# Prefetch of the first two expert row blocks: paired early gathers into two row buffers, with reordered list scatters and reworked waits on the Pool, Scalar and Vector queues

A Trainium2 kernel in raw Bass, reviewed for correctness before it was run.

## The reference

~~~python
import numpy as np
import jax
import jax.numpy as jnp
def _softmax(x, axis=-1):
    return jax.nn.softmax(x, axis=axis)
def _gelu(x):
    return jax.nn.gelu(x, approximate=True)
def _silu(x):
    return jax.nn.silu(x)
def _sigmoid(x):
    return jax.nn.sigmoid(x)
def _layernorm(x, axis=-1, eps=1e-05):
    m = jnp.mean(x, axis=axis, keepdims=True)
    v = jnp.var(x, axis=axis, keepdims=True)
    return (x - m) / jnp.sqrt(v + eps)
def _scatter_add(tgt, idx, src, axis=0):
    return tgt.at[idx].add(src)
def _segment_sum(src, seg, n):
    return jax.ops.segment_sum(src, seg, n)
kernel_name = 'mk_flamingo_gated_d1_seqx_r4_21e41c'
def setup_inputs(seed: int=0):
    np.random.seed(seed)
    _w = jnp.asarray
    def _rec_inputs():
        import jax
        import jax.numpy as jnp
        _rk = jax.random.key(seed)
        x = -0.0005207 + 1.001 * jax.random.normal(jax.random.fold_in(_rk, 1), (8, 256, 512), jnp.float32)
        _lenS = 256 - jax.random.randint(jax.random.fold_in(_rk, 7), (8,), 0, max(1, 256 // 4) + 1, jnp.int32)
        _lenS2 = 256 - jax.random.randint(jax.random.fold_in(_rk, 8), (8,), 0, max(1, 256 // 4) + 1, jnp.int32)
        _ctx_2048P = jax.random.normal(jax.random.fold_in(_rk, 11), (8, 16, 512), jnp.float32)
        _ctx_2048c = jax.random.dirichlet(jax.random.fold_in(_rk, 511), 0.3 * jnp.ones((16,), jnp.float32), (8, 256))
        _ctx_2048t = jnp.einsum('bsk,bkd->bsd', _ctx_2048c, _ctx_2048P)
        _ctx_2048t = _ctx_2048t * jax.lax.rsqrt(jnp.mean(jnp.square(_ctx_2048t)) + 1e-12) * 0.953939
        ctx_2048 = -0.000514642 + 1.00011 * (_ctx_2048t + 0.3 * jax.random.normal(jax.random.fold_in(_rk, 611), (8, 256, 512), jnp.float32))
        _g = jax.random.normal(jax.random.fold_in(_rk, 9001), (2, 1), jnp.float32)
        _g = jnp.sign(_g) * jnp.maximum(jnp.abs(_g), 1.0) + (_g == 0) * 1.0
        g_xattn = _g[0]
        g_ffn = _g[1]
        return (x, ctx_2048, g_xattn, g_ffn)
    x, ctx_2048, g_xattn, g_ffn = _rec_inputs()
    def _L0_xattn_setup():
        import jax, jax.numpy as jnp
        import numpy as np
        from math import sqrt
        key = jax.random.key(seed)
        kq, kk, kv = jax.random.split(key, 3)
        B, D, N = (8, 128, 512)
        Q = jax.random.normal(kq, (B, D, N), dtype=jnp.float32)
        K = jax.random.normal(kk, (B, D, N), dtype=jnp.float32)
        V = jax.random.normal(kv, (B, D, N), dtype=jnp.float32)
        return {'Q': Q, 'K': K, 'V': V}
    _L0_xattn_all = _L0_xattn_setup()
    _L0_xattn_in = {k: v for k, v in _L0_xattn_all.items() if k in ()}
    del _L0_xattn_all
    def _L0_ffn_setup():
        import jax, jax.numpy as jnp
        import numpy as np
        ALPHA = 1.702
        LIMIT = 7.0
        EPS = 1e-05
        TOP_K = 4
        key = jax.random.key(seed)
        ks = jax.random.split(key, 8)
        B, S, H, I, E = (2, 128, 512, 512, 16)
        return {'x': jax.random.normal(ks[0], (B, S, H), jnp.float32), 'norm_w': jnp.ones((H,), jnp.float32), 'gate_w': jax.random.normal(ks[1], (E, H), jnp.float32) * 0.02, 'gate_b': jax.random.normal(ks[2], (E,), jnp.float32) * 0.02, 'w1': jax.random.normal(ks[3], (E, 2 * I, H), jnp.float32) * 0.02, 'b1': jax.random.normal(ks[4], (E, 2 * I), jnp.float32) * 0.02, 'w2': jax.random.normal(ks[5], (E, H, I), jnp.float32) * 0.02, 'b2': jax.random.normal(ks[6], (E, H), jnp.float32) * 0.02}
    _L0_ffn_all = _L0_ffn_setup()
    _L0_ffn_in = {k: v for k, v in _L0_ffn_all.items() if k in ('norm_w', 'gate_w', 'gate_b', 'w1', 'b1', 'w2', 'b2')}
    del _L0_ffn_all
    return {'x': x, 'ctx_2048': ctx_2048, 'g_xattn': g_xattn, 'g_ffn': g_ffn, 'L0_ffn_norm_w': _L0_ffn_in['norm_w'], 'L0_ffn_gate_w': _L0_ffn_in['gate_w'], 'L0_ffn_gate_b': _L0_ffn_in['gate_b'], 'L0_ffn_w1': _L0_ffn_in['w1'], 'L0_ffn_b1': _L0_ffn_in['b1'], 'L0_ffn_w2': _L0_ffn_in['w2'], 'L0_ffn_b2': _L0_ffn_in['b2']}
def reference(x, ctx_2048, g_xattn, g_ffn, L0_ffn_norm_w, L0_ffn_gate_w, L0_ffn_gate_b, L0_ffn_w1, L0_ffn_b1, L0_ffn_w2, L0_ffn_b2):
    import jax
    import jax.numpy as jnp
    def _L0_xattn_ref(Q, K, V):
        import jax, jax.numpy as jnp
        import numpy as np
        from math import sqrt
        dk = Q.shape[1]
        x = jnp.einsum('bdn,bdm->bnm', Q, K) / sqrt(dk)
        score = jax.nn.sigmoid(x)
        out = jnp.einsum('bvn,bnm->bvm', V, score)
        return out
    def _L0_ffn_ref(x, norm_w, gate_w, gate_b, w1, b1, w2, b2):
        import jax, jax.numpy as jnp
        import numpy as np
        ALPHA = 1.702
        LIMIT = 7.0
        EPS = 1e-05
        TOP_K = 4
        B, S, H = x.shape
        M = B * S
        E = gate_w.shape[0]
        xf = x.reshape(M, H)
        t = xf * jax.lax.rsqrt(jnp.mean(xf * xf, axis=-1, keepdims=True) + EPS) * norm_w
        logits = t @ gate_w.T + gate_b
        vals, idx = jax.lax.top_k(logits, TOP_K)
        gates_k = jax.nn.softmax(vals, axis=-1)
        G = jnp.zeros((M, E), x.dtype).at[jnp.arange(M)[:, None], idx].set(gates_k)
        h = jnp.einsum('mh,eoh->emo', t, w1) + b1[:, None, :]
        a = jnp.minimum(h[..., ::2], LIMIT)
        b = jnp.clip(h[..., 1::2], -LIMIT, LIMIT)
        act = a * jax.nn.sigmoid(ALPHA * a) * (b + 1.0)
        y = jnp.einsum('emi,edi->emd', act, w2) + b2[:, None, :]
        delta = jnp.einsum('me,emd->md', G, y)
        return x + delta.reshape(B, S, H)
    x = x + jnp.tanh(g_xattn[0]) * _L0_xattn_ref(_layernorm(x, axis=-1), ctx_2048, ctx_2048)
    x = x + jnp.tanh(g_ffn[0]) * _L0_ffn_ref(_layernorm(x, axis=-1), L0_ffn_norm_w, L0_ffn_gate_w, L0_ffn_gate_b, L0_ffn_w1, L0_ffn_b1, L0_ffn_w2, L0_ffn_b2)
    return x
_drawn_inputs = setup_inputs
def setup_inputs(seed=0):
    import zlib
    import numpy as np
    out = dict(_drawn_inputs(seed))
    spreads = {'L0_ffn_norm_w': (1.0, 0.6)}
    factors = {'L0_ffn_gate_w': 8.0,
     'L0_ffn_gate_b': 8.0,
     'L0_ffn_w1': 8.0,
     'L0_ffn_b1': 8.0,
     'L0_ffn_w2': 8.0,
     'L0_ffn_b2': 64.0}
    for name, (base, spread) in spreads.items():
        noise = np.random.default_rng([zlib.crc32(name.encode()), seed]).standard_normal(out[name].shape)
        drawn = base * np.exp(spread * noise) if base else spread * noise
        out[name] = jnp.asarray(drawn.astype(out[name].dtype))
    for name, factor in factors.items():
        out[name] = (out[name] * factor).astype(out[name].dtype)
    return out
~~~

## The kernel before

This version passed the check below.

Parts that the change does not touch are left out, as marked.

~~~python
from contextlib import ExitStack
import concourse.bass as bass
from concourse import mybir
ALU = mybir.AluOpType
ACT = mybir.ActivationFunctionType
AX = mybir.AxisListType
F32 = mybir.dt.float32
F32R = mybir.dt.float32r
I32 = mybir.dt.int32
U32 = mybir.dt.uint32
P = 128
TOPK = 4
LIMIT = 7.0
ALPHA = 1.702
EPS = 1e-5
DMA = 16
PIECE = 512
def gated_attention_moe(nc, x, ctx_k, ctx_v, gates_in, norm_w, gate_wt, gate_b, w_cat, b_cat, out):
    T, H = x.shape
    B = ctx_v.shape[0]
    S = T // B
    E = gate_b.shape[0]
    I = H
    J = S // P
    KT = H // P
    WCOLS = w_cat.shape[2]
    W1COLS = KT * 2 * I
    NP1 = W1COLS // PIECE
    NPW = WCOLS // PIECE
    SHARE = NPW // 3
    PER_LOAD = 2
    LOADS = NPW // PER_LOAD
    BPE = T // P
    CAP = E * BPE
    MAXB = T * TOPK // P + E
    MAXG = MAXB + 5
    PAIRS = J * TOPK
    t_rows = nc.dram_tensor("t_rows", [T + P, H], F32, kind="Internal").ap()
    list_rows = nc.dram_tensor("list_rows", [P * CAP, 2], F32, kind="Internal").ap()
    with ExitStack() as ctx:
        def sb(name, shape, dt=F32, stack=ctx):
            return stack.enter_context(nc.sbuf_tensor(name, shape, dt))
        def sem(name):
            return ctx.enter_context(nc.semaphore(name))
        ident = sb("ident", [P, P])
        ident_r = sb("ident_r", [P, P], F32R)
        upper = sb("upper", [P, P])
        upper_r = sb("upper_r", [P, P], F32R)
        ones = sb("ones", [P, P])
        ones_r = sb("ones_r", [P, P], F32R)
        gate_in_sb = sb("gate_in_sb", [P, 2])
        tanh_g = sb("tanh_g", [P, 2])
        minus_tanh = sb("minus_tanh", [P, 2])
        norm_w_bc = sb("norm_w_bc", [P, H])
        gate_b_bc = sb("gate_b_bc", [P, E])
        gate_wt_sb = sb("gate_wt_sb", [P, KT, E])
        iota_e = sb("iota_e", [P, E])
        iota_i = sb("iota_i", [P, MAXG], I32)
        iota_g = sb("iota_g", [P, MAXG])
        tok_i = sb("tok_i", [P, PAIRS], I32)
        pad_i = sb("pad_i", [P, 1], I32)
        zeros = sb("zeros", [P, H])
        lists = sb("lists", [P, CAP + 3, 2])
        last_block = sb("last_block", [P, E], I32)
        block_col = sb("block_col", [P, MAXG], I32)
        raw = sb("raw", [P, WCOLS])
        w_hi = [sb("w_hi_even", [P, WCOLS], F32R), None]
        w_lo = [sb("w_lo_even", [P, WCOLS], F32R), None]
        bias = sb("bias", [P, 2, 3 * H])
        first_list = sb("first_list", [P, 2, 2])
        first_i = sb("first_i", [P, 1], I32)
        gather_idx = sb("gather_idx", [P, 1], U32)
        add_idx = sb("add_idx", [P, 1], U32)
        add_gate = sb("add_gate", [P, 1])
        xg = sb("xg", [P, H])
        xs_hi = sb("xs_hi", [P, H], F32R)
        xs_lo = sb("xs_lo", [P, H], F32R)
        xt_hi = sb("xt_hi", [P, KT, P], F32R)
        xt_lo = sb("xt_lo", [P, KT, P], F32R)
        up_a = sb("up_a", [P, I])
        up_m = sb("up_m", [P, I])
        up_b = sb("up_b", [P, I])
        up_s = sb("up_s", [P, I])
        up_u = sb("up_u", [P, I])
        hid = sb("hid", [P, I])
        hid_hi = sb("hid_hi", [P, I], F32R)
        hid_lo = sb("hid_lo", [P, I], F32R)
        ht_hi = sb("ht_hi", [P, KT, P], F32R)
        ht_lo = sb("ht_lo", [P, KT, P], F32R)
        y_sb = sb("y_sb", [P, H])
        y_out = sb("y_out", [P, H])
        a = ExitStack()
        x_sb = sb("x_sb", [P, 4, J, H], F32, a)
        k_sb = sb("k_sb", [P, J, H], F32, a)
        v_sb = sb("v_sb", [P, KT, S], F32, a)
        q = sb("q", [P, J, H], F32, a)
        score = sb("score", [P, KT, H], F32, a)
        x1 = sb("x1", [P, J, H], F32, a)
        z = sb("z", [P, J, H], F32, a)
        base = sb("base", [P, J, H], F32, a)
        t_sb = sb("t_sb", [P, J, H], F32, a)
        t_t = sb("t_t", [P, J, KT, P], F32, a)
        stats = sb("stats", [P, 2, J, 6], F32, a)
        mv = sb("mv", [P, 2, J, 2], F32, a)
# ... lines 105 to 112 left out
        top = sb("top", [P, J, 8], F32, a)
        top_i = sb("top_i", [P, J, 8], U32, a)
        top_f = sb("top_f", [P, J, TOPK], F32, a)
        diff = sb("diff", [P, J, TOPK], F32, a)
# ... lines 117 to 142 left out
        ps = [ctx.enter_context(nc.psum_tensor(f"bank{i}", [P, 512], F32)) for i in range(8)]
# ... lines 144 to 160 left out
        vec = sem("vec")
        pool_own = sem("pool_own")
        norm_ready, z_ready = sem("norm_ready"), sem("z_ready")
        radicand_ready, root_ready, q_ready = sem("radicand_ready"), sem("root_ready"), sem("q_ready")
# ... lines 165 to 168 left out
        base_ready, t_ready = sem("base_ready"), sem("t_ready")
        base_out, t_out = sem("base_out"), sem("t_out")
        tt_mm, tt_ready = sem("tt_mm"), sem("tt_ready")
        logit_mm, diff_ready, sig_ready = sem("logit_mm"), sem("diff_ready"), sem("sig_ready")
        logit_read = sem("logit_read")
        chosen_ready, rank_mm, entry_ready = sem("chosen_ready"), sem("rank_mm"), sem("entry_ready")
        carry_ready = sem("carry_ready")
        list_out, list_in = sem("list_out"), sem("list_in")
        first_in, first_ready = sem("first_in"), sem("first_ready")
        count_mm, table_ready = sem("count_mm"), sem("table_ready")
        pool_gate = sem("pool_gate")
        raw_in = [sem(f"raw_in{k}") for k in range(LOADS)]
        bias_in = sem("bias_in")
        hi_ready, lo_ready = sem("hi_ready"), sem("lo_ready")
        gathered = sem("gathered")
        xs_hi_ready, xs_lo_ready = sem("xs_hi_ready"), sem("xs_lo_ready")
        xt_mm, xt_ready = sem("xt_mm"), sem("xt_ready")
        a_mm, b_mm, a_read, b_read = sem("a_mm"), sem("b_mm"), sem("a_read"), sem("b_read")
        m_ready, sg_ready, hid_ready = sem("m_ready"), sem("sg_ready"), sem("hid_ready")
        hid_hi_ready, hid_lo_ready = sem("hid_hi_ready"), sem("hid_lo_ready")
        ht_mm, ht_ready = sem("ht_mm"), sem("ht_ready")
        y_mm, y_ready, yo_ready = sem("y_mm"), sem("y_ready"), sem("yo_ready")
        add_args, added = sem("add_args"), sem("added")
        x_v = x.rearrange("(b j p) h -> b p j h", j=J, p=P)
        k_v = ctx_k.rearrange("(b j p) h -> b p j h", j=J, p=P)
        v_v = ctx_v.rearrange("b (n p) s -> b p n s", p=P)
        out_v = out[0:T, :].rearrange("(b j p) h -> b p j h", j=J, p=P)
        t_v = t_rows[0:T, :].rearrange("(b j p) h -> b p j h", j=J, p=P)
        def wait_past(eng, s, value):
            if not isinstance(value, int) or value > 0:
                eng.wait_ge(s, value)
        def entries_of(b):
            own = isinstance(b, int) and b == B - 1
            return places[own], entries[own]
        def at(view, b):
            return view[bass.ds(b, 1)].squeeze(0) if not isinstance(b, int) else view[b]
        def over_experts(eng, block, alone=None):
            def more(e, parity, nth, start, end):
                with eng.If(start < end):
                    if alone is None or nth == 3:
                        with eng.Fori(start, end) as before:
                            block(e, parity, before + 1, before, 3)
                    else:
                        block(e, parity, start + 1, start, nth)
                        more(e, parity, nth + 1, start + 1, end)
                if alone is not None and nth < 3:
                    with eng.If(end <= start):
                        alone(e, parity, nth)
            def expert(e, parity):
                before = eng.value_load(last_block[0:1, bass.ds(e - 1, 1)], min_val=0, max_val=MAXB)
                end = eng.value_load(last_block[0:1, bass.ds(e, 1)], min_val=0, max_val=MAXB)
                block(e, parity, before + 1, before, 0)
                more(e, parity, 1, before + 1, end)
            block(0, 0, 0, None, 0)
            eng.wait_ge(table_ready, 1)
            end = eng.value_load(last_block[0:1, 0:1], min_val=0, max_val=MAXB)
            more(0, 0, 1, 0, end)
            with eng.Fori(1, E - 1, 2) as e:
                expert(e, 1)
                expert(e + 1, 0)
            expert(E - 1, (E - 1) % 2)
            return eng.value_load(last_block[0:1, E - 1:E], min_val=0, max_val=MAXB)
        block_ = ctx.enter_context(nc.Block())
        @block_.sync
        def _(sp):
            def load_raw(e, parts):
                for k in parts:
                    c = slice(k * PER_LOAD * PIECE, (k + 1) * PER_LOAD * PIECE)
                    sp.dma_start(raw[:, c], w_cat[bass.ds(e, 1), :, c].squeeze(0)).then_inc(raw_in[k], DMA)
            def load_bias(e, parity):
                sp.dma_start(bias[:, parity, :], b_cat[bass.ds(e, 1), :].squeeze(0).partition_broadcast(P)
                             ).then_inc(bias_in, DMA)
            sp.dma_start(x_sb[:, 0], at(x_v, 0)).then_inc(x_in, DMA)
# ... lines 242 to 248 left out
            def load_x(b):
                sp.wait_ge(x_in, DMA * b)
                sp.dma_start(x_sb[:, bass.ds(b % 4, 1)].squeeze(1), at(x_v, b)).then_inc(x_in, DMA)
            def load_k(b):
                sp.wait_ge(s_mm[KT - 1], b)
# ... lines 254 to 257 left out
            def stores(b):
                sp.wait_ge(t_ready, J * (b + 1))
                sp.dma_start(at(t_v, b), t_sb[:]).then_inc(t_out, DMA)
                sp.wait_ge(base_ready, b + 1)
                sp.dma_start(at(out_v, b), base[:]).then_inc(base_out, DMA)
# ... lines 263 to 267 left out
            sp.wait_ge(dve_const, 1)
            sp.dma_start(t_rows[T:T + P, :], zeros[:]).then_inc(spare_out, DMA)
            sp.dma_start(out[T:T + P, :], zeros[:]).then_inc(spare_out, DMA)
            load_k(1)
            load_v(1)
            with sp.Fori(1, B - 3) as b:
                load_k(b + 1)
                stores(b - 1)
# ... lines 276 to 283 left out
            sp.wait_ge(list_out, DMA * PAIRS * (B - 2))
            sp.dma_start(first_list[:], list_rows.rearrange("(p c) w -> p c w", p=P)[:, 0:2, :]
                         ).then_inc(first_in, DMA)
            stores(B - 2)
            stores(B - 1)
            sp.wait_ge(list_out, DMA * PAIRS * B)
            sp.dma_start(lists[:, 0:CAP, :], list_rows.rearrange("(p c) w -> p c w", p=P)).then_inc(list_in, DMA)
            sp.wait_ge(table_ready, 1)
            load_bias(1, 1)
            for k in range(LOADS):
                sp.wait_ge(gathered, (2 if k < 2 else 3) * DMA)
                sp.wait_ge(hi_ready, (k + 1) * PER_LOAD)
                sp.wait_ge(lo_ready, (k + 1) * PER_LOAD)
# ... lines 297 to 305 left out
            raw_loads(0)
            with sp.Fori(1, E - 3, 2) as e:
                for k, parity in ((0, 1), (1, 0)):
                    sp.sem_inc(sp_gate, 1)
                    before = sp.value_load(last_block[0:1, bass.ds(e + k - 1, 1)], min_val=0, max_val=MAXB)
                    expert_loads(e + k, parity, before)
                    raw_loads(e + k)
# ... lines 313 to 315 left out
                if e + 2 < E:
                    raw_loads(e)
        @block_.gpsimd
        def _(pool):
            pool.memset(ident[:], 0.0).then_inc(pool_const, 1)
            pool.memset(upper[:], 1.0).then_inc(pool_const, 1)
            pool.wait_ge(pool_const, 2)
            pool.affine_select(out=ident[:], in_=ident[:], compare_op=ALU.not_equal, fill=1.0, base=0,
                               pattern=[[-1, P]], channel_multiplier=1).then_inc(ident_ready, 1)
            pool.affine_select(out=upper[:], in_=upper[:], compare_op=ALU.is_gt, fill=0.0, base=0,
                               pattern=[[1, P]], channel_multiplier=-1)
            pool.iota(iota_i[:], pattern=[[1, MAXG]], base=0, channel_multiplier=0)
            pool.iota(tok_i[:], pattern=[[P, J], [0, TOPK]], base=0, channel_multiplier=1)
            pool.iota(pad_i[:], pattern=[[0, 1]], base=T, channel_multiplier=1).then_inc(pool_const, 1)
            def scatter_entries(b):
                pool.wait_ge(entry_ready, b + 1)
                pool.sem_inc(pool_gate, 1)
                place, entry = entries_of(b)
                for j in range(J):
                    for k in range(TOPK):
                        pool.indirect_dma_start(
                            out=list_rows, out_offset=bass.IndirectOffsetOnAxis(
                                ap=place[:, j, k:k + 1].bitcast(U32), axis=0),
                            in_=entry[:, j, k, :], in_offset=None).then_inc(list_out, DMA)
            pool.wait_ge(pads_out, DMA)
            scatter_entries(0)
            with pool.Fori(1, B - 2) as b:
                scatter_entries(b)
            pool.wait_ge(first_in, DMA)
            scatter_entries(B - 2)
            def column(g):
                return pool.value_load(block_col[0:1, bass.ds(g, 1)], min_val=0, max_val=CAP + 2)
            def gather(g, source=None):
                if source is None:
                    c = column(g)
                    source = lists[:, bass.ds(c, 1), 0]
                wait_past(pool, gathered, DMA * g)
                pool.sem_inc(pool_gate, 1)
                pool.tensor_copy(gather_idx[:], source).then_inc(pool_own, 1)
                wait_past(pool, xs_hi_ready, g)
                wait_past(pool, xs_lo_ready, g)
                pool.wait_ge(pool_own, g + 1)
                pool.sem_inc(pool_gate, 1)
                pool.indirect_dma_start(
                    out=xg[:], out_offset=None, in_=t_rows,
                    in_offset=bass.IndirectOffsetOnAxis(ap=gather_idx[:], axis=0)).then_inc(gathered, DMA)
            def add_rows(g):
                c = column(g)
                pool.wait_ge(added, DMA * (g + 1))
                pool.sem_inc(pool_gate, 1)
                pool.tensor_copy(add_idx[:], lists[:, bass.ds(c, 1), 0])
                pool.tensor_copy(add_gate[:], lists[:, bass.ds(c, 1), 1]).then_inc(add_args, 1)
                pool.wait_ge(add_args, g + 1)
                pool.wait_ge(yo_ready, g + 2)
                pool.sem_inc(pool_gate, 1)
                pool.indirect_dma_start(
                    out=out, out_offset=bass.IndirectOffsetOnAxis(ap=add_idx[:], axis=0),
                    in_=y_out[:], in_offset=None, compute_op=ALU.add).then_inc(added, DMA)
            pool.wait_ge(t_out, DMA * B)
            pool.wait_ge(spare_out, 2 * DMA)
            pool.wait_ge(first_ready, 1)
            tokens = pool.value_load(first_i[0:1, 0:1], min_val=0, max_val=T)
            with pool.If(tokens >= 2 * P):
                gather(0, first_list[:, 0:1, 0])
            scatter_entries(B - 1)
            with pool.If(tokens >= 2 * P):
                gather(1, first_list[:, 1:2, 0])
            pool.wait_ge(base_out, DMA * B)
            pool.tensor_copy(add_idx[:], pad_i[:]).then_inc(spare_ready, 1)
            pool.wait_ge(spare_ready, 1)
            pool.indirect_dma_start(
                out=out, out_offset=bass.IndirectOffsetOnAxis(ap=add_idx[:], axis=0),
                in_=zeros[:], in_offset=None, compute_op=ALU.add).then_inc(added, DMA)
            pool.wait_ge(list_in, DMA)
            pool.wait_ge(table_ready, 1)
            with pool.If(tokens < 2 * P):
                gather(0)
                gather(1)
            gather(2)
            def block(e, parity, g, before, nth):
                if before is not None:
                    add_rows(before)
                gather(g + 3)
            last = over_experts(pool, block)
            add_rows(last)
            pool.wait_ge(added, DMA * (last + 2))
            pool.wait_ge(gathered, DMA * (last + 4))
        @block_.scalar
        def _(act):
            def split_hi(e, parity, k):
                c = slice(k * PIECE, (k + 1) * PIECE)
                act.wait_ge(raw_in[k // PER_LOAD], DMA * (e + 1))
                act.activation(w_hi[parity][:, c], raw[:, c], ACT.Copy).then_inc(hi_ready, 1)
            def roots(r):
                act.wait_ge(radicand_ready, r + 1)
                act.activation(root[:], radicand[:], ACT.Sqrt).then_inc(root_ready, 1)
            def x_of(b, j):
                if isinstance(b, int):
                    return x_sb[:, b % 4, j, :]
                return x_sb[:, bass.ds(b % 4, 1), j, :].squeeze(1)
            def q_rows(b):
                act.wait_ge(norm_ready, b + 1)
                wait_past(act, s_mm[KT - 1], b)
                for j in range(J):
                    ins = act.activation(q[:, j, :], x_of(b, j), ACT.Identity, scale=inverse[:, 0, j:j + 1],
                                         bias=shift[:, 0, j:j + 1])
# ... lines 422 to 441 left out
            def turned_out(b):
                wait_past(act, logit_mm, b)
                for j in range(J):
                    act.wait_ge(tt_mm, J * b + j + 1)
                    act.activation(t_t[:, j].rearrange("p k t -> p (k t)"), ps_t[j][:], ACT.Copy
                                   ).then_inc(tt_ready, 1)
            def gate_sigmoid(b):
# ... lines 449 to 457 left out
            act.wait_ge(ident_ready, 1)
            act.activation(ident_r[:], ident[:], ACT.Copy).then_inc(ident_r_ready, 1)
            act.wait_ge(pool_const, 3)
            act.activation(upper_r[:], upper[:], ACT.Copy)
            act.wait_ge(dve_const, 1)
            act.activation(ones_r[:], ones[:], ACT.Copy).then_inc(count_const, 1)
            def round_(b, q_row=True, pieces=()):
                sigmoids(b, [0])
                roots(b + 1)
                z_rows(b - 1)
                sigmoids(b, range(1, KT))
                turned_out(b - 1)
                if q_row:
                    q_rows(b + 1)
                base_rows(b - 1)
                for k in pieces:
                    split_hi(0, 0, k)
                gate_sigmoid(b - 1)
            round_(1)
            with act.Fori(2, B - 2) as b:
                round_(b)
            round_(B - 2, pieces=range(NPW // 2))
            round_(B - 1, False, pieces=range(NPW // 2, NPW))
            roots(B + 1)
            z_rows(B - 1)
            turned_out(B - 1)
            base_rows(B - 1)
            gate_sigmoid(B - 1)
            def rows_hi(g):
                act.wait_ge(gathered, DMA * (g + 1))
                wait_past(act, xt_mm, g)
                act.activation(xs_hi[:], xg[:], ACT.Copy).then_inc(xs_hi_ready, 1)
            def rows_turned(g):
                act.wait_ge(xt_mm, g + 1)
                wait_past(act, b_mm, g)
                act.activation(xt_hi[:].rearrange("p k t -> p (k t)"), ps_x_hi, ACT.Copy)
                act.activation(xt_lo[:].rearrange("p k t -> p (k t)"), ps_x_lo, ACT.Copy).then_inc(xt_ready, 1)
            act.sem_inc(ht_ready, 1)
            act.sem_inc(yo_ready, 1)
            rows_hi(0)
            rows_turned(0)
            def hidden_turned(g):
                act.wait_ge(ht_mm, g + 1)
                act.activation(ht_hi[:].rearrange("p k t -> p (k t)"), ps_h_hi, ACT.Copy)
                act.activation(ht_lo[:].rearrange("p k t -> p (k t)"), ps_h_lo, ACT.Copy).then_inc(ht_ready, 1)
            def scale_rows(g):
                act.wait_ge(y_ready, g + 2)
                act.wait_ge(add_args, g + 1)
                act.wait_ge(added, DMA * (g + 1))
                act.activation(y_out[:], y_sb[:], ACT.Copy, scale=add_gate[:, 0:1]).then_inc(yo_ready, 1)
            def split_some(e, parity, nth, first, end):
                if nth < 3 and not (isinstance(e, int) and e == E - 1):
                    for k in range(nth * SHARE + first, nth * SHARE + end):
                        split_hi(e + 1, 1 - parity, k)
            def block(e, parity, g, before, nth):
                if nth == 0 and before is not None:
                    act.wait_ge(b_mm, before + 1)
                early, late = (0, 0) if before is None else (2, SHARE)
                split_some(e, parity, nth, 0, early)
                if before is not None:
                    hidden_turned(before)
                act.wait_ge(m_ready, g + 1)
                act.activation(up_s[:], up_m[:], ACT.Sigmoid, scale=ALPHA).then_inc(sg_ready, 1)
                if before is None:
                    rows_hi(1)
                split_some(e, parity, nth, early, late)
                rows_turned(g + 1)
                act.wait_ge(hid_ready, g + 1)
                act.activation(hid_hi[:], hid[:], ACT.Copy).then_inc(hid_hi_ready, 1)
                rows_hi(g + 2)
                if before is not None:
                    scale_rows(before)
                split_some(e, parity, nth, late, SHARE)
            def alone(e, parity, nth):
                split_some(e, parity, nth, 0, SHARE)
            last = over_experts(act, block, alone)
            hidden_turned(last)
            scale_rows(last)
        @block_.vector
        def _(dve):
            class Own:
                def __init__(self):
                    self.base, self.k = 0, 0
                def next_round(self, base):
                    self.base, self.k = base, 0
            own = Own()
            def link(ins, gate=False):
                own.k += 1
                ins.then_inc(vec, 1)
                dve.wait_ge(vec, own.base + own.k)
                if gate:
                    dve.sem_inc(dve_gate, 1)
            dve.memset(ones[:], 1.0)
# ... lines 551 to 557 left out
            dve.tensor_copy(pads[:, :, 0], pad_i[:].broadcast_to([P, CAP])).then_inc(pads_ready, 1)
            dve.memset(lists[:, CAP:CAP + 3, :], 0.0)
            link(dve.tensor_copy(col_g[:, 0:1], pad_i[:]))
            link(dve.tensor_copy(lists[:, CAP:CAP + 3, 0], col_g[:, 0:1].broadcast_to([P, 3])))
            def x_of(b, j):
                if isinstance(b, int):
                    return x_sb[:, b % 4, j, :]
                return x_sb[:, bass.ds(b % 4, 1), j, :].squeeze(1)
            def norm_stats(which, src):
                for j in range(J):
# ... lines 568 to 580 left out
            def inverses(r, only_q=False):
                dve.wait_ge(root_ready, r + 1)
                link(dve.reciprocal(inverse[:], root[:]))
                wait_past(dve, q_ready, min(r, B) if isinstance(r, int) else r)
                dve.scalar_tensor_tensor(out=shift[:], in0=mv[:, :, :, 0], scalar=-1.0, in1=inverse[:, 0:2, :],
                                         op0=ALU.mult, op1=ALU.mult).then_inc(norm_ready, 1)
                if only_q:
                    return
                wait_past(dve, base_ready, r - 2)
                dve.tensor_scalar(base_scale[:], inverse[:, 1, :], tanh_g[:, 1:2], 1.0, ALU.mult, ALU.add)
# ... lines 591 to 605 left out
            def token_rows(b):
                wait_past(dve, t_out, DMA * b)
                wait_past(dve, tt_mm, J * b)
                for j in range(J):
# ... lines 610 to 612 left out
            def choose(b):
# ... lines 614 to 620 left out
                dve.tensor_tensor(diff[:], top[:, :, 0:TOPK], top[:, :, 0:1].broadcast_to([P, J, TOPK]),
                                  ALU.subtract).then_inc(diff_ready, 1)
                for j in range(J):
                    ins = dve.max_index(top_i[:, j, :], top[:, j, :], logits[:, j, :])
                link(ins)
                link(dve.tensor_copy(top_f[:], top_i[:, :, 0:TOPK]))
                link(dve.tensor_tensor(hot[:], iota_e[:].unsqueeze(1).unsqueeze(1).broadcast_to([P, J, TOPK, E]),
                                       top_f[:].unsqueeze(3).broadcast_to([P, J, TOPK, E]), ALU.is_equal))
                with nc.allow_low_precision(reason="zeros and ones are exact"):
                    dve.tensor_reduce(chosen[:], hot[:].rearrange("p j k e -> p j e k"), AX.X, ALU.add
                                      ).then_inc(chosen_ready, 1)
            def weigh(b):
# ... lines 633 to 638 left out
                place, entry = entries_of(b)
                if entry is entries[0]:
                    wait_past(dve, list_out, DMA * PAIRS * b)
                dve.scalar_tensor_tensor(out=entry[:, :, :, 1], in0=ex[:], scalar=tanh_g[:, 1:2],
# ... lines 643 to 667 left out
            def split_lo(e, parity, k):
                c = slice(k * PIECE, (k + 1) * PIECE)
                dve.wait_ge(hi_ready, NPW * e + k + 1)
                dve.tensor_tensor(w_lo[parity][:, c], raw[:, c], w_hi[parity][:, c].bitcast(F32), ALU.subtract
                                  ).then_inc(lo_ready, 1)
            link(dve.memset(mv[:], 1.0))
# ... lines 674 to 692 left out
                    q_stats(b + 2)
                for k in pieces:
                    split_lo(0, 0, k)
                choose(b - 1)
            round_(1, enters=False)
            start = own.base + own.k
            links = 28
            round_(2)
            with dve.Fori(3, B - 2) as b:
                own.next_round(dve.snap(b * links + (start - 2 * links)))
                round_(b)
                assert own.k == links, own.k
            own.next_round(start + (B - 4) * links)
            round_(B - 2, False, pieces=range(NPW // 2))
            round_(B - 1, False, pieces=range(NPW // 2, NPW))
            attended(B - 1)
            radicands()
            weigh(B - 2)
            inverses(B + 1)
            token_rows(B - 1)
            dve.wait_ge(rank_mm, B - 1)
            dve.tensor_copy(first_i[:], ps_r[:, J * E:J * E + 1]).then_inc(first_ready, 1)
            enter(B - 2)
            choose(B - 1)
            weigh(B - 1)
            enter(B - 1)
            def rows_lo(g):
                dve.wait_ge(xs_hi_ready, g + 1)
                dve.tensor_tensor(xs_lo[:], xg[:], xs_hi[:].bitcast(F32), ALU.subtract).then_inc(xs_lo_ready, 1)
            rows_lo(0)
            dve.wait_ge(count_mm, 1)
            link(dve.tensor_scalar(n_f[:], ps_r[:, 0:E], float(P - 1), None, ALU.add))
            link(dve.tensor_copy(n_i[:], n_f[:]))
            link(dve.tensor_scalar(n_i[:], n_i[:], P.bit_length() - 1, None, ALU.logical_shift_right))
            link(dve.tensor_copy(n_f[:], n_i[:]))
            link(dve.tensor_scalar(n_f[:], n_f[:], 1.0, None, ALU.max))
            link(dve.tensor_tensor_scan(n_end[:], ones[:, 0:E], n_f[:], 0.0, ALU.mult, ALU.add))
            link(dve.tensor_scalar(skip[:], n_end[:], -1.0, None, ALU.add))
            dve.tensor_copy(last_block[:], skip[:])
            link(dve.tensor_scalar(n_f[:], n_f[:], -1.0, float(BPE), ALU.mult, ALU.add))
            link(dve.tensor_tensor(passed[:], iota_g[:].unsqueeze(2).broadcast_to([P, MAXG, E]),
                                   n_end[:].unsqueeze(1).broadcast_to([P, MAXG, E]), ALU.is_ge))
            link(dve.tensor_tensor(passed[:], passed[:], n_f[:].unsqueeze(1).broadcast_to([P, MAXG, E]), ALU.mult))
            link(dve.tensor_reduce(col_g[:], passed[:, :, 0:E - 1], AX.X, ALU.add))
            link(dve.tensor_tensor(col_g[:], col_g[:], iota_g[:], ALU.add))
            dve.tensor_copy(block_col[:], col_g[:]).then_inc(table_ready, 1)
            start_b = own.base + own.k
            links_b = 3
            dve.sem_inc(y_ready, 1)
            def out_rows(g, parity):
                dve.wait_ge(y_mm, g + 1)
                dve.wait_ge(yo_ready, g + 1)
                dve.tensor_tensor(y_sb[:], ps_y[:], bias[:, parity, 2 * I:], ALU.add).then_inc(y_ready, 1)
            def split_some(e, parity, nth, first, end):
                if nth < 3 and not (isinstance(e, int) and e == E - 1):
                    for k in range(nth * SHARE + first, nth * SHARE + end):
                        split_lo(e + 1, 1 - parity, k)
            def block(e, parity, g, before, nth):
                own.next_round(start_b if before is None else dve.snap(g * links_b + start_b))
                if nth == 0:
                    dve.wait_ge(bias_in, DMA * (e + 1))
                dve.wait_ge(a_mm, g + 1)
                link(dve.tensor_tensor(up_a[:], ps_a[:], bias[:, parity, 0:I], ALU.add))
                dve.tensor_scalar(up_m[:], up_a[:], LIMIT, None, ALU.min).then_inc(m_ready, 1)
                early = 0 if before is None else SHARE - 1
                split_some(e, parity, nth, 0, early)
                if before is None:
                    rows_lo(1)
                dve.wait_ge(b_mm, g + 1)
                link(dve.tensor_tensor(up_b[:], ps_b[:], bias[:, parity, I:2 * I], ALU.add))
                link(dve.tensor_scalar(up_b[:], up_b[:], LIMIT, -LIMIT, ALU.min, ALU.max))
                dve.scalar_tensor_tensor(out=up_u[:], in0=up_b[:], scalar=1.0, in1=up_m[:],
                                         op0=ALU.add, op1=ALU.mult).then_inc(b_read, 1)
                dve.wait_ge(sg_ready, g + 1)
                dve.wait_ge(b_read, g + 1)
                dve.tensor_tensor(hid[:], up_u[:], up_s[:], ALU.mult).then_inc(hid_ready, 1)
                if before is not None:
                    out_rows(before, 1 - parity if nth == 0 else parity)
                dve.wait_ge(hid_hi_ready, g + 1)
                dve.tensor_tensor(hid_lo[:], hid[:], hid_hi[:].bitcast(F32), ALU.subtract).then_inc(hid_lo_ready, 1)
                rows_lo(g + 2)
                split_some(e, parity, nth, early, SHARE)
            def alone(e, parity, nth):
                split_some(e, parity, nth, 0, SHARE)
            last = over_experts(dve, block, alone)
            out_rows(last, (E - 1) % 2)
        @block_.tensor
        def _(pe):
            def scores(b, ns):
                for n in ns:
                    if n == 0:
                        pe.wait_ge(q_ready, b + 1)
                        pe.wait_ge(k_in, DMA * (b + 1))
                    if n == 0:
                        wait_past(pe, s_sig[KT - 1], b)
                    elif n == 3:
# ... lines 789 to 844 left out
            round_(1, False)
            with pe.Fori(2, B) as b:
                round_(b)
            ranks(B - 2)
# ... lines 849 to 853 left out
            def turn(dst_hi, dst_lo, src_hi, src_lo):
                for dst, src in ((dst_hi, src_hi), (dst_lo, src_lo)):
                    for k in range(KT):
                        c = slice(k * P, (k + 1) * P)
                        ins = pe.transpose(dst[:, c], src[:, c], ident_r[:])
                return ins
            def turn_rows(g):
                pe.wait_ge(xs_hi_ready, g + 1)
                pe.wait_ge(xs_lo_ready, g + 1)
                wait_past(pe, xt_ready, g)
                turn(ps_x_hi, ps_x_lo, xs_hi, xs_lo).then_inc(xt_mm, 1)
            def turn_hidden(g):
                pe.wait_ge(hid_hi_ready, g + 1)
# ... lines 867 to 869 left out
            def product(dst, hi, lo, wh, wl, col, step):
                n = 0
                for k in range(KT):
                    c = slice(col + k * step, col + k * step + 512)
                    for lhs, rhs in ((hi, wh), (hi, wl), (lo, wh)):
                        ins = pe.matmul(dst[:], lhs[:, k, :], rhs[:, c], start=n == 0, stop=n == 3 * KT - 1)
                        n += 1
                return ins
            def down(g, parity):
                pe.wait_ge(ht_ready, g + 2)
# ... lines 880 to 882 left out
            def block(e, parity, g, before, nth):
# ... lines 884 to 888 left out
                product(ps_a, xt_hi, xt_lo, w_hi[parity], w_lo[parity], 0, 2 * I).then_inc(a_mm, 1)
                if before is not None:
                    turn_hidden(before)
                wait_past(pe, b_read, g)
                product(ps_b, xt_hi, xt_lo, w_hi[parity], w_lo[parity], I, 2 * I).then_inc(b_mm, 1)
                turn_rows(g + 1)
                if before is not None:
                    down(before, 1 - parity if nth == 0 else parity)
                if nth == 0:
                    pe.wait_ge(hi_ready, NPW * (e + 1))
# ... lines 899 to 902 left out
def kernel(**inputs):
# ... lines 904 to 911 left out
    B, S, H = x.shape
# ... lines 913 to 916 left out
    arrays = {
# ... lines 918 to 923 left out
        "in_gate_b": np.asarray(inputs["L0_ffn_gate_b"]),
        "in_w": np.concatenate([w1, w2], axis=2),
        "in_b": np.concatenate([b1, np.asarray(inputs["L0_ffn_b2"])], axis=1),
    }
    arrays = {k: np.ascontiguousarray(v) for k, v in arrays.items()}
    nc = bacc.Bacc("TRN2", target_bir_lowering=False, num_devices=1)
    args = [nc.dram_tensor(k, v.shape, mybir.dt.from_np(v.dtype), kind="ExternalInput").ap()
            for k, v in arrays.items()]
    out = nc.dram_tensor("out_rows", [B * S + 128, H], F32, kind="ExternalOutput").ap()
    gated_attention_moe(nc, *args, out)
    r = run_bass_kernel_spmd(nc, [arrays], core_ids=[0])
    return r.results[0]["out_rows"][:B * S].reshape(B, S, H)
~~~

## The change

The first two gathered row blocks of expert 0 are fetched together, before the scatters of the last two batches, so that the expert phase starts sooner. The second block gets its own buffer, `xg_second`, and one copy fills both index columns in `first_idx`. The hi and lo splits of block 1 move ahead of the first expert block. Later gathers keep using `xg` and `gather_idx`, with their counts adjusted to the new start.

~~~diff
--- before.py
+++ after.py
@@ -71,9 +71,11 @@
         first_i = sb("first_i", [P, 1], I32)
         gather_idx = sb("gather_idx", [P, 1], U32)
         add_idx = sb("add_idx", [P, 1], U32)
         add_gate = sb("add_gate", [P, 1])
+        first_idx = sb("first_idx", [P, 2], U32)
         xg = sb("xg", [P, H])
+        xg_second = sb("xg_second", [P, H])
         xs_hi = sb("xs_hi", [P, H], F32R)
         xs_lo = sb("xs_lo", [P, H], F32R)
         xt_hi = sb("xt_hi", [P, KT, P], F32R)
         xt_lo = sb("xt_lo", [P, KT, P], F32R)
@@ -199,8 +201,10 @@
                 eng.wait_ge(s, value)
         def entries_of(b):
             own = isinstance(b, int) and b == B - 1
             return places[own], entries[own]
+        def rows_of(g):
+            return xg_second if isinstance(g, int) and g == 1 else xg
         def at(view, b):
             return view[bass.ds(b, 1)].squeeze(0) if not isinstance(b, int) else view[b]
         def over_experts(eng, block, alone=None):
             def more(e, parity, nth, start, end):
@@ -340,21 +344,25 @@
             pool.wait_ge(pads_out, DMA)
             scatter_entries(0)
             with pool.Fori(1, B - 2) as b:
                 scatter_entries(b)
-            pool.wait_ge(first_in, DMA)
-            scatter_entries(B - 2)
             def column(g):
                 return pool.value_load(block_col[0:1, bass.ds(g, 1)], min_val=0, max_val=CAP + 2)
-            def gather(g, source=None):
-                if source is None:
-                    c = column(g)
-                    source = lists[:, bass.ds(c, 1), 0]
-                wait_past(pool, gathered, DMA * g)
+            def gather_first(columns):
+                pool.tensor_copy(first_idx[:], columns).then_inc(pool_own, 2)
+                pool.wait_ge(pool_own, 2)
+                for k, rows in enumerate((xg, xg_second)):
+                    pool.indirect_dma_start(
+                        out=rows[:], out_offset=None, in_=t_rows,
+                        in_offset=bass.IndirectOffsetOnAxis(ap=first_idx[:, k:k + 1], axis=0)).then_inc(gathered, DMA)
+            def gather(g):
+                c = column(g)
+                pool.wait_ge(gathered, DMA * g)
                 pool.sem_inc(pool_gate, 1)
-                pool.tensor_copy(gather_idx[:], source).then_inc(pool_own, 1)
-                wait_past(pool, xs_hi_ready, g)
-                wait_past(pool, xs_lo_ready, g)
+                pool.tensor_copy(gather_idx[:], lists[:, bass.ds(c, 1), 0]).then_inc(pool_own, 1)
+                read = 1 if isinstance(g, int) else g
+                pool.wait_ge(xs_hi_ready, read)
+                pool.wait_ge(xs_lo_ready, read)
                 pool.wait_ge(pool_own, g + 1)
                 pool.sem_inc(pool_gate, 1)
                 pool.indirect_dma_start(
                     out=xg[:], out_offset=None, in_=t_rows,
@@ -370,28 +378,28 @@
                 pool.sem_inc(pool_gate, 1)
                 pool.indirect_dma_start(
                     out=out, out_offset=bass.IndirectOffsetOnAxis(ap=add_idx[:], axis=0),
                     in_=y_out[:], in_offset=None, compute_op=ALU.add).then_inc(added, DMA)
-            pool.wait_ge(t_out, DMA * B)
+            pool.wait_ge(first_in, DMA)
+            pool.wait_ge(first_ready, 1)
+            pool.wait_ge(t_out, DMA * (B - 1))
             pool.wait_ge(spare_out, 2 * DMA)
-            pool.wait_ge(first_ready, 1)
             tokens = pool.value_load(first_i[0:1, 0:1], min_val=0, max_val=T)
             with pool.If(tokens >= 2 * P):
-                gather(0, first_list[:, 0:1, 0])
+                gather_first(first_list[:, :, 0])
+            scatter_entries(B - 2)
             scatter_entries(B - 1)
-            with pool.If(tokens >= 2 * P):
-                gather(1, first_list[:, 1:2, 0])
             pool.wait_ge(base_out, DMA * B)
             pool.tensor_copy(add_idx[:], pad_i[:]).then_inc(spare_ready, 1)
             pool.wait_ge(spare_ready, 1)
             pool.indirect_dma_start(
                 out=out, out_offset=bass.IndirectOffsetOnAxis(ap=add_idx[:], axis=0),
                 in_=zeros[:], in_offset=None, compute_op=ALU.add).then_inc(added, DMA)
             pool.wait_ge(list_in, DMA)
             pool.wait_ge(table_ready, 1)
+            pool.wait_ge(t_out, DMA * B)
             with pool.If(tokens < 2 * P):
-                gather(0)
-                gather(1)
+                gather_first(lists[:, 0:2, 0])
             gather(2)
             def block(e, parity, g, before, nth):
                 if before is not None:
                     add_rows(before)
@@ -485,9 +493,9 @@
             gate_sigmoid(B - 1)
             def rows_hi(g):
                 act.wait_ge(gathered, DMA * (g + 1))
                 wait_past(act, xt_mm, g)
-                act.activation(xs_hi[:], xg[:], ACT.Copy).then_inc(xs_hi_ready, 1)
+                act.activation(xs_hi[:], rows_of(g)[:], ACT.Copy).then_inc(xs_hi_ready, 1)
             def rows_turned(g):
                 act.wait_ge(xt_mm, g + 1)
                 wait_past(act, b_mm, g)
                 act.activation(xt_hi[:].rearrange("p k t -> p (k t)"), ps_x_hi, ACT.Copy)
@@ -495,8 +503,9 @@
             act.sem_inc(ht_ready, 1)
             act.sem_inc(yo_ready, 1)
             rows_hi(0)
             rows_turned(0)
+            rows_hi(1)
             def hidden_turned(g):
                 act.wait_ge(ht_mm, g + 1)
                 act.activation(ht_hi[:].rearrange("p k t -> p (k t)"), ps_h_hi, ACT.Copy)
                 act.activation(ht_lo[:].rearrange("p k t -> p (k t)"), ps_h_lo, ACT.Copy).then_inc(ht_ready, 1)
@@ -517,10 +526,8 @@
                 if before is not None:
                     hidden_turned(before)
                 act.wait_ge(m_ready, g + 1)
                 act.activation(up_s[:], up_m[:], ACT.Sigmoid, scale=ALPHA).then_inc(sg_ready, 1)
-                if before is None:
-                    rows_hi(1)
                 split_some(e, parity, nth, early, late)
                 rows_turned(g + 1)
                 act.wait_ge(hid_ready, g + 1)
                 act.activation(hid_hi[:], hid[:], ACT.Copy).then_inc(hid_hi_ready, 1)
@@ -717,9 +724,9 @@
             weigh(B - 1)
             enter(B - 1)
             def rows_lo(g):
                 dve.wait_ge(xs_hi_ready, g + 1)
-                dve.tensor_tensor(xs_lo[:], xg[:], xs_hi[:].bitcast(F32), ALU.subtract).then_inc(xs_lo_ready, 1)
+                dve.tensor_tensor(xs_lo[:], rows_of(g)[:], xs_hi[:].bitcast(F32), ALU.subtract).then_inc(xs_lo_ready, 1)
             rows_lo(0)
             dve.wait_ge(count_mm, 1)
             link(dve.tensor_scalar(n_f[:], ps_r[:, 0:E], float(P - 1), None, ALU.add))
             link(dve.tensor_copy(n_i[:], n_f[:]))
@@ -748,17 +755,17 @@
                     for k in range(nth * SHARE + first, nth * SHARE + end):
                         split_lo(e + 1, 1 - parity, k)
             def block(e, parity, g, before, nth):
                 own.next_round(start_b if before is None else dve.snap(g * links_b + start_b))
+                if before is None:
+                    rows_lo(1)
                 if nth == 0:
                     dve.wait_ge(bias_in, DMA * (e + 1))
                 dve.wait_ge(a_mm, g + 1)
                 link(dve.tensor_tensor(up_a[:], ps_a[:], bias[:, parity, 0:I], ALU.add))
                 dve.tensor_scalar(up_m[:], up_a[:], LIMIT, None, ALU.min).then_inc(m_ready, 1)
                 early = 0 if before is None else SHARE - 1
                 split_some(e, parity, nth, 0, early)
-                if before is None:
-                    rows_lo(1)
                 dve.wait_ge(b_mm, g + 1)
                 link(dve.tensor_tensor(up_b[:], ps_b[:], bias[:, parity, I:2 * I], ALU.add))
                 link(dve.tensor_scalar(up_b[:], up_b[:], LIMIT, -LIMIT, ALU.min, ALU.max))
                 dve.scalar_tensor_tensor(out=up_u[:], in0=up_b[:], scalar=1.0, in1=up_m[:],
~~~

## The check

The check is the build for the chip, then a run in the instruction-level simulator with its race detector on. The run must end, and the outputs must be finite and agree with the reference within bounds. The ways it can end:

A. it passes
B. a data race: two accesses to the same memory (SBUF, PSUM or DRAM) that nothing orders, a PSUM bank conflict among them
C. a semaphore race: a wait that different increments can meet, or an increment or clear that is not ordered with a wait and can change what the wait sees
D. deadlock or hang: instructions wait on each other for ever, whether the build finds the cycle, the simulator stops, or the run times out
E. NaN or inf turns up in an output or on the way
F. wrong values: finite, but they differ from the reference by more than the check allows
G. a read of memory that was never written or still holds another tile's data, or an access out of bounds
H. the build refuses the kernel: no space, an operand or instruction that the hardware rules do not allow, or a check of the builder such as low-precision accumulation
I. the chip stops the program with an error

## The review, before the run

Sizes: B=8, J=2, E=16, T=2048, PAIRS=8, MAXG=85.

**`gathered`, first wait.** `gather_first` issues two indirect DMAs back to back, and each ends in `.then_inc(gathered, DMA)`. Nothing waits between them. The Scalar queue's `rows_hi(0)` then runs `act.wait_ge(gathered, DMA * (g + 1))`, which is 16, and reads `xg`.

Each DMA adds its 16 as separate engine completions. The Trainium skill's "DMA: Bandwidth & Descriptors" says that two in-flight DMAs on one semaphore can fill a count before the first has landed, and that sharing a queue does not order them. Eight increments from each gather reach 16 with `xg` half written.

Before the change, `wait_past(pool, gathered, DMA * g)` and the wait on `xs_hi_ready` kept one gather in flight. The rest of the kernel keeps this discipline. `load_x` waits `x_in >= DMA * b` before the next load, `raw_in` has one semaphore per load, and `list_out` and `spare_out` are waited on only at totals of everything issued. The wait for 16 in `rows_hi(0)` breaks it. The waits at 32 are sound, since `gather(2)` is issued only after 32.

**`xg` reuse.** `read = 1 if isinstance(g, int) else g` is right only for `gather(2)`, where `xg` last held block 0.
- `over_experts` calls `block(0, 0, 0, None, 0)`, so Pool runs `gather(g + 3)` with the integer 3.
- At that point `xg` holds block 2, so `xs_hi_ready` and `xs_lo_ready` must reach 3. Pool waits for 1.
- `gathered >= 48` shows only that block 2 landed, not that `rows_hi(2)` and `rows_lo(2)` read it. Those run late in block 0, after `hid_ready` and `hid_hi_ready`.
- The DMA of block 3 can therefore overwrite `xg` under both readers.
- The unrolled trips of expert 0 also pass integers, giving `gather(4)` and `gather(5)` the same weak wait. `add_rows` orders only part of those.

This is a second fault, a data race on `xg`, and it comes later in the run.

**`t_rows`.** The early gather waits `t_out >= DMA * (B - 1)` while the store of batch 7 may be in flight. `first_list` is read after the scatters of batches 0 to 5, so its indices name rows already stored. `token_rows(B - 1)` waits for the store of batch 6, so that count is unambiguous. A conflict appears only if the whole source tensor counts as read. Eight scatters into `list_rows` already run together in the version that passed.

**`list_rows`.** Pool still waits `first_in` before `scatter_entries(B - 2)`. Safe.

**`pool_own`.** `then_inc(pool_own, 2)`, then one increment per later gather: `gather(2)` waits for 3 and `gather(3)` for 4. The counts fit. An increment of 2 on a compute instruction is unusual and carries a small build risk.

**`first_idx`.** It is written once in the taken branch, waited on through `pool_own`, and never reused. Safe.

**`xs_hi` and `xs_lo` for block 1.** `rows_hi(1)` waits `xt_mm >= 1`, which covers the transpose of block 0 and, through `xs_lo_ready`, the Vector read. `rows_lo(1)` waits `xs_hi_ready >= 2`. Safe. `rows_of` selects `xg_second` only for integer 1, and both users reach it.

**Deadlock.** Pool's new order needs `first_ready`, which precedes `enter(B - 2)` on the Vector queue, so no cycle appears. With fewer than 256 tokens, `rows_lo(0)` precedes `table_ready` and the late gather would never run. That hazard existed before and the check did not reach it.

**Space, numerics.** `xg_second` adds 2 KiB and `first_idx` 8 bytes per partition. The arithmetic is unchanged.

Least trusted place: the pair of gathers sharing `gathered` against the wait for 16 in `rows_hi(0)`. It is reached before the `xg` overwrite.

A 4%, B 33%, C 54%, D 2%, E 1%, F 3%, G 1%, H 2%, I 0%.

Forecast: C

## The result

The version failed with a semaphore race.

~~~text
SemaphoreRace: Activation (I-1574) waits for semaphore $164 gathered >= 16, which can be met by Pool (I-508) (incremented it to 16) and also by Pool (I-511) (incremented it to 32): on hardware the wait may pass after either.
~~~

## The repair

A later version passed the same check. Against the failing version:

~~~diff
--- before.py
+++ after.py
@@ -353,19 +353,19 @@
                 for k, rows in enumerate((xg, xg_second)):
                     pool.indirect_dma_start(
                         out=rows[:], out_offset=None, in_=t_rows,
                         in_offset=bass.IndirectOffsetOnAxis(ap=first_idx[:, k:k + 1], axis=0)).then_inc(gathered, DMA)
             def gather(g):
                 c = column(g)
                 pool.wait_ge(gathered, DMA * g)
                 pool.sem_inc(pool_gate, 1)
                 pool.tensor_copy(gather_idx[:], lists[:, bass.ds(c, 1), 0]).then_inc(pool_own, 1)
-                read = 1 if isinstance(g, int) else g
+                read = 1 if isinstance(g, int) and g == 2 else g
                 pool.wait_ge(xs_hi_ready, read)
                 pool.wait_ge(xs_lo_ready, read)
                 pool.wait_ge(pool_own, g + 1)
                 pool.sem_inc(pool_gate, 1)
                 pool.indirect_dma_start(
                     out=xg[:], out_offset=None, in_=t_rows,
                     in_offset=bass.IndirectOffsetOnAxis(ap=gather_idx[:], axis=0)).then_inc(gathered, DMA)
             def add_rows(g):
                 c = column(g)
@@ -486,19 +486,19 @@
                 round_(b)
             round_(B - 2, pieces=range(NPW // 2))
             round_(B - 1, False, pieces=range(NPW // 2, NPW))
             roots(B + 1)
             z_rows(B - 1)
             turned_out(B - 1)
             base_rows(B - 1)
             gate_sigmoid(B - 1)
             def rows_hi(g):
-                act.wait_ge(gathered, DMA * (g + 1))
+                act.wait_ge(gathered, DMA * (max(g, 1) + 1 if isinstance(g, int) else g + 1))
                 wait_past(act, xt_mm, g)
                 act.activation(xs_hi[:], rows_of(g)[:], ACT.Copy).then_inc(xs_hi_ready, 1)
             def rows_turned(g):
                 act.wait_ge(xt_mm, g + 1)
                 wait_past(act, b_mm, g)
                 act.activation(xt_hi[:].rearrange("p k t -> p (k t)"), ps_x_hi, ACT.Copy)
                 act.activation(xt_lo[:].rearrange("p k t -> p (k t)"), ps_x_lo, ACT.Copy).then_inc(xt_ready, 1)
             act.sem_inc(ht_ready, 1)
             act.sem_inc(yo_ready, 1)
~~~

## Which parts matter

Each of these was run through the same check:

- only the part of the repair at lines 362 to 362 (from `read = 1 if isinstance(g, int) else g`) of the failing version: failed with a semaphore race, as before
- only the part of the repair at lines 495 to 495 (from `act.wait_ge(gathered, DMA * (g + 1))`) of the failing version: failed with a data race ("RaceCondition: Single-core race (core 0) / WRITE(xg) without proper synchronization with prior op READ(xg) which is Activation instruction #139, but this WRITE is only synchronized with Activation instructions through #131. The current op is SDMA packets on SWDGE queue 0 (qPoolDynamic) engines 0,1,2,3,4,5,6,7,8,9,10,11,12,13,14,15 (#68 on engine 0). / Prior Instruction I-1591 : ACT Activation wait:S[xt_mm]>=2 out=[dt.float32r@xs_hi_set:[[512, 128], [1, 512]]] in=[dt.float32@xg_set:[[512, 128], [1, 512]], 0, 1, 0] func=ActivationFunctionType.Copy  update:")

## Why

**The fault the tool named.** `gather_first` issues two indirect DMAs in one loop, into `xg` and then `xg_second`. Each ends in `.then_inc(gathered, DMA)`, with DMA = 16, and nothing waits between them. Both can be in flight while `gathered` climbs from 0 to 32.

The Scalar queue's `rows_hi(0)` runs `act.wait_ge(gathered, DMA * (g + 1))`, which is a wait for 16, and then reads `xg`. That wait is meant to say that the first gather has landed. With both in flight, 16 may also be reached by a mix of increments from the two. The message says this: `gathered >= 16` "can be met by Pool (I-508) (incremented it to 16) and also by Pool (I-511) (incremented it to 32)".

Before the change, `wait_past(pool, gathered, DMA * g)` stood ahead of every gather, so `gather(1)` was not issued until `gathered` had reached 16. `gather_first` dropped that wait.

**What cures it.** The repair changes the wait in `rows_hi` to `DMA * (max(g, 1) + 1 if isinstance(g, int) else g + 1)`. Only integer g = 0 gets a new value, 32 in place of 16; g = 1 still gives 32 and g = 2 still gives 48. At 32 everything issued so far must have landed, because `gather(2)` is issued only after its own `pool.wait_ge(gathered, DMA * g)`, also 32. No other increment can fill that count, so this is a cure. Its price is that block 0 now waits for block 1's gather as well.

**A second fault behind it.** The other hunk repairs `read = 1 if isinstance(g, int) else g`. The value 1 is right for `gather(2)`, since `xg` last held block 0 and block 1 sits in `xg_second`. But the first block also passes an integer, so `gather(3)` waited for 1 too. Later gathers did not: Pool calls `over_experts` without `alone`, so `more` goes straight to `Fori`, g is a runtime value there, and `read` is g.

For `gather(3)`, `xg` holds block 2. Its readers finish when `xs_hi_ready` and `xs_lo_ready` reach 3. The wait `gathered >= 48` proves only that block 2 landed, not that it was read. The condition `isinstance(g, int) and g == 2` restores the wait for g.

**What the runs of parts decide.**
- With only the `read` line repaired, the semaphore race stayed. That line has nothing to do with the reported message.
- With only the `gathered` wait repaired, the semaphore race went and a data race on `xg` appeared.
- So both hunks are needed, each for its own fault.

In the data race the prior read waits `xt_mm>=2` and reads `xg`. That fits `rows_hi(2)`, whose `wait_past(act, xt_mm, g)` gives 2; `rows_hi(1)` waits for 1 and reads `xg_second`.

**Not settled.** The message does not name the gather that overwrites; `gather(3)` is the next writer of `xg` in the code. Two separate semaphores for the two gathers would also separate the counts, without making block 0 wait for block 1; not run.

## On a chip

The semaphore race could do harm: the Trainium skill's "DMA: Bandwidth & Descriptors" says that each of 16 engines posts its own increment, and reports stale data on trn2 when two DMAs in flight shared one semaphore, so `rows_hi(0)` could read `xg` before all of its rows had landed. By the code, the later overwrite of `xg` could also corrupt block 2 if the gather overtook its readers. No chip run is shown, so how often either would occur is unknown.

## The review in hindsight

The review's forecast was right, and its deciding step was the count on `gathered`. It saw that `gather_first` issues two DMAs with nothing between them, that `rows_hi(0)` waits for 16, and that "Eight increments from each gather reach 16 with `xg` half written." It compared this with the wait that the old code had, and with the kernel's other DMA semaphores. It also closed the waits at 32 by noting that `gather(2)` is issued only after 32.

It found the second fault too: "`xg` holds block 2, so `xs_hi_ready` and `xs_lo_ready` must reach 3. Pool waits for 1." The run with only the `gathered` wait repaired reported a data race on `xg` whose prior read fits `rows_hi(2)`.

The review chose C over B because the wait for 16 is reached before the overwrite, and the run of the failing version stopped on the semaphore race. One detail was wrong: it gave `gather(4)` and `gather(5)` the same weak wait. Pool passes no `alone`, so its trips of expert 0 after the first block run in `Fori` with a runtime g and wait for g; of the gathers, `gather(3)` alone had too weak a wait. The forecast did not rest on that detail.

## What to carry to other kernels

When a change issues DMAs together that used to go one at a time, recheck every wait on their shared semaphore: a wait for less than everything issued so far can be met by a mix of completions. Wait for the total of every DMA that can have been issued by then, give each DMA in flight its own semaphore, or keep a wait for the earlier count ahead of the next DMA.

When a special case is keyed on `isinstance(g, int)`, list every integer that the code of that engine passes (engines may unroll differently), and for each one work out what the buffer holds and which count shows that its readers have finished. Expect a second fault behind the first, since the check stopped at the first here.
